# A change to a kernel

A Trainium2 kernel in Tile for eight cores. Each change is traced through the code before it is run; then its result is given, and at the end why.

## The inputs

From the reference program:

~~~python
kernel_name = 'mk_decoder_postln_d1_seqx_r4_2cbf70'
~~~

The reference program's inputs, by name, type and shape, before any split over the cores:

~~~text
x: bfloat16 [32, 256, 256]
ctx_1024: bfloat16 [32, 77, 256]
L0_attn_time_decay: bfloat16 [256]
L0_attn_time_first: bfloat16 [256]
L0_attn_time_mix_k: bfloat16 [1, 1, 256]
L0_attn_time_mix_v: bfloat16 [1, 1, 256]
L0_attn_time_mix_r: bfloat16 [1, 1, 256]
L0_attn_Wk: bfloat16 [256, 256]
L0_attn_Wv: bfloat16 [256, 256]
L0_attn_Wr: bfloat16 [256, 256]
L0_attn_Wo: bfloat16 [256, 256]
L0_xattn_Wq: bfloat16 [256, 256]
L0_xattn_Wk: bfloat16 [256, 256]
L0_xattn_Wv: bfloat16 [256, 256]
L0_xattn_Wo: bfloat16 [256, 256]
L0_xattn_q_norm_w: bfloat16 [16]
L0_xattn_k_norm_w: bfloat16 [16]
L0_ffn_w_gate: bfloat16 [1024, 256]
L0_ffn_w_up: bfloat16 [1024, 256]
L0_ffn_w_down: bfloat16 [256, 1024]
~~~

## The kernel

This version passes the check below. Lines that stand in the diff are not repeated here, as marked.

~~~python
from contextlib import ExitStack
import ml_dtypes
import numpy as np
import concourse.bass as bass
from concourse import mybir
DT = mybir.dt
AF = mybir.ActivationFunctionType
OP = mybir.AluOpType
AX = mybir.AxisListType
BF, F16, F32 = DT.bfloat16, DT.float16, DT.float32
CORE = ("core_a", "core_b", "hbm")
NB, T, C, S, H, D = 4, 256, 256, 77, 16, 16
NT = NB * T
INNER = 1024
MAGIC = 1536.0
NEG = -1.0e38
JC = [128, 128, 128, 128, 104]
def input_shard_spec():
# ... lines 19 to 43 stand in the diff
        fr = theta ** (-np.arange(0, D, 2, dtype=np.float32) / D)
        ang = fr[f][:, None].astype(np.float32) * np.arange(n, dtype=np.float32)[None]
        return np.cos(ang), np.sin(ang) * sgn
    qc, qs = trig(T, 32.0)
    kc, ks = trig(S, 1000.0)
    rep = np.zeros((128, 256), np.float32)
    for o in range(128):
        rep[o % 16, o] = 1.0
# ... lines 52 to 82 stand in the diff
        tc.sbuf_pool(name="work", bufs=2) as wp,
        tc.psum_pool(name="ps", bufs=1) as pp,
        ExitStack() as stack,
    ):
        raw_scope = ExitStack()
# ... lines 88 to 212 stand in the diff
            for b in range(2):
# ... lines 214 to 250 stand in the diff
            rd = wp.tile([128, 512], BF, name="rd")
# ... lines 252 to 270 stand in the diff
                ps = bank((128, 2, 256))
                for q in range(2):
                    i = 2 * pair + q
                    for kb in range(2):
                        mm(ps[:, q, :], lhs(kb, i), wt[:, kb, :], kb == 0, False)
                    for kb in range(2):
# ... lines 277 to 293 stand in the diff
                    PE.transpose(ps[:, 128 * i:128 * i + 128], xn[:, i, 128 * cb:128 * cb + 128], K("ident"))
                A.copy(x1T[:, half, cb, :], ps[:])
# ... lines 296 to 308 stand in the diff
        nws = cp.tile([128, 2, 2], F32, name="nws")
        V.tensor_copy(nws[:], nps[:])
        qcw = cp.tile([128, 2, 256], BF, name="qcw")
        V.tensor_scalar(qcw[:, 0, :], K("qc"), nws[:, 0, 0:1], None, OP.mult)
        V.tensor_scalar(qcw[:, 1, :], K("qs"), nws[:, 1, 0:1], None, OP.mult)
# ... lines 314 to 325 stand in the diff
            ss = bank()
            mm(ss[:, 0:n], K("blk"), sq[:, 0:n], True, True)
            lq = wp.tile([128, 512], F32, name="lq", bufs=1)
            A.activation(lq[:, 0:n], ss[:, 0:n], AF.Ln, bias=epsln[:, 1:2])
            rq = wp.tile([128, 512], BF, name="rq")
            A.activation(rq[:, 0:n], lq[:, 0:n], AF.Exp, scale=-0.5)
            r1 = wp.tile([128, 512], BF, name="r1")
            r2 = wp.tile([128, 512], BF, name="r2")
            def v3(ap):
# ... lines 335 to 361 stand in the diff
            ps = bank2((128, NB, 256))
            for b in range(NB):
# ... lines 364 to 385 stand in the diff
        V.reciprocal(winv[:], wmean[:])
# ... lines 387 to 422 stand in the diff
                b = half * 2 + i // 2
                for g in range(2):
                    ps = bank2()
                    for q in range(2):
                        mm(ps[:, q, 0:4 * S], qr[:, g, 128 * i:128 * i + 128],
                           kblk[:, g, b, 4 * q:4 * q + 4, :], True, True)
                    V.tensor_reduce(mxs[:, i, 8 * g:8 * g + 8].rearrange("p (a h) -> p a h", a=2),
                                    ps[:, :, 0:4 * S].rearrange("p a (h s) -> p a h s", h=4), AX.X, OP.max)
            mps = bank((16, 512), BF)
            for i in range(4):
                PE.transpose(mps[:, 128 * i:128 * i + 128], mxs[:, i, :], K("ident"))
            mxT = wp.tile([16, 512], BF, name="mxT")
            V.tensor_copy(mxT[:], mps[:])
            for bi in range(2):
                b = half * 2 + bi
                ts = slice(256 * bi, 256 * bi + 256)
                pt = wp.tile([128, 2, 5, 256], BF, name="pt")
                p4 = bank((128, 2, 256))
                for g in range(2):
                    ps = bank2((128, 4, 256))
                    kf = kblk[:, g, b, :, :].rearrange("p h s -> p (h s)")
                    for j in range(5):
                        nr = JC[j]
                        dst = ps[:, j, :] if j < 4 else p4[0:nr, g, :]
                        mm(dst, kf[:, 128 * j:128 * j + nr], qr[:, g, ts], True, False)
                        mm(dst, K("neg", 640 * g + 128 * j, nr, 16), mxT[:, ts], False, True)
                    A.activation(pt[:, g, 0:4, :], ps[:], AF.Exp)
                A.activation(pt[0:104, :, 4, :], p4[0:104], AF.Exp)
                nm = bank((128, 2, 256))
                dn = bank((128, 2, 256))
# ... lines 453 to 471 stand in the diff
            rs = lp.tile([128, 4], F32, name="rs")
# ... lines 473 to 480 stand in the diff
                    PE.transpose(ps[:, cb, 128 * i:128 * i + 128], xq[:, i, 128 * cb:128 * cb + 128], id16[:])
            A.activation(xqT[:], ps[:], AF.Identity, bias=negm[:])
            gsc = lp.tile([128, 4], F32, name="gsc")
# ... lines 484 to 491 stand in the diff
                for dst, w_ in ((gp, wg), (up, wu)):
                    for n in range(2):
                        for kb in range(2):
# ... lines 495 to 501 stand in the diff
                V.tensor_reduce(ah[:, 0:1], hh[:], AX.X, OP.max, apply_absolute_value=True)
                V.tensor_scalar(ah[:, 1:2], ah[:, 0:1], usc[:, i:i + 1], 1e-5, OP.mult, OP.max)
                V.tensor_scalar(ah[:, 1:2], ah[:, 1:2], 1.0 / 127.0, None, OP.mult)
                V.reciprocal(ah[:, 2:3], ah[:, 1:2])
# ... lines 506 to 512 stand in the diff
                hT = lp.tile([128, 8, 128], BF, name="hT")
                A.activation(hT[:].rearrange("p a t -> p (a t)"), hps[:], AF.Identity, bias=negm[:])
# ... lines 515 to 538 stand in the diff
~~~

## The check

Each version is built for the chip and then run in the instruction-level simulator with its race detector on. The run must end, and the outputs must be finite and agree with the reference within bounds. A version can fail by a data race, a semaphore race, a deadlock, NaN or inf, wrong values, a read of memory that it has not written, or a refusal by the build. The simulator fills memory that was never written with NaN and refuses most reads of bytes that still belong to an earlier tile. Tile gives a tile its slot at its first write; tiles of one tag take their slots in the order in which the code first writes them, while other ready work may be reordered; a deadlock over slots is found when the kernel is built. The race detector takes semaphore waits and drains, with what follows from them, as order. Queue order serves between TensorE's matmuls and transposes, except in the row-tile case below; on another engine it does not order a compute instruction's write after an earlier compute instruction's read, whatever the distance. It also counts as data races, when nothing orders them, two engines on one PSUM bank and 32-partition quadrant, reads included; two matmuls from different row tiles of one tiling mode into one bank and quadrant; and two Pool instructions in which different Q7 cores both read or both write the same 16 partitions, the cores being counted from each operand's start partition. A wait on an engine's compute instruction covers its earlier compute instructions. Most reads of SBUF or PSUM bytes last written under another tensor's name are refused, padding included.

## Change 1, to the kernel above

~~~diff
--- before.py
+++ after.py
@@ -19,25 +19,19 @@
     return {"x": (CORE, None, None), "ctx_1024": (CORE, None, None)}
 def _tables():
     ident = np.eye(128, dtype=np.float32)
-    part = np.zeros((128, 128), np.float32)
-    for o in range(128):
-        part[(o // 16) * 16 + (o % 16 + 8) % 16, o] = 1.0
     blk = np.zeros((128, 128), np.float32)
+    hm = np.zeros((128, 8), np.float32)
     for o in range(128):
         blk[(o // 16) * 16:(o // 16) * 16 + 16, o] = 1.0 / D
+        hm[o, o // 16] = 1.0
     onesblk = np.zeros((128, 5, 128), np.float32)
     neg = np.zeros((16, 2, 640), np.float32)
-    vmask = np.zeros((128, 5, 3), np.float32)
     for j in range(5):
         for p in range(JC[j]):
             h = (128 * j + p) // S
             onesblk[p, j, 16 * h:16 * h + 16] = 1.0
-            vmask[p, j, h - (128 * j) // S] = 1.0
             for g in range(2):
                 neg[8 * g + h, g, 128 * j + p] = -1.0
-    kmask = np.zeros((128, 2), np.float32)
-    for o in range(128):
-        kmask[o, (o // 16) % 2] = 1.0
     f = np.arange(128) % 8
     sgn = np.where((np.arange(128) % 16) < 8, -1.0, 1.0)[:, None]
     def trig(n, theta):
@@ -52,31 +46,29 @@
         rep[(o % 16 + 8) % 16, 128 + o] = 1.0
     negp = np.zeros((128, 1280), np.float32)
     negp[:16] = neg.reshape(16, 1280)
+    first = {"ident": ident, "nident": -ident}
     cols = {
-        "ident": ident, "nident": -ident, "part": part, "blk": blk,
-        "ones": onesblk.reshape(128, 640), "neg": negp,
+        "blk": blk, "ones": onesblk.reshape(128, 640), "neg": negp,
         "qc": qc, "qs": qs, "kc": kc * 0.25, "ks": ks * 0.25, "rep": rep,
     }
-    fcols = {"vmask": vmask.reshape(128, 15), "kmask": kmask,
-             "mean": np.full((128, 128), 1.0 / (INNER * C), np.float32)}
-    return cols, fcols
+    fcols = {"hm": hm, "mean": np.full((128, 128), 1.0 / (INNER * C), np.float32)}
+    return first, cols, fcols
 def kernel(tc, ins, outs):
     nc = tc.nc
     V, A, G, PE, SP = nc.vector, nc.scalar, nc.gpsimd, nc.tensor, nc.sync
-    cols, fcols = _tables()
-    off, o = {}, 0
-    for k, a in cols.items():
-        off[k] = (o, a.shape[1])
-        o += a.shape[1]
-    ctab = nc.inline_tensor(np.concatenate(list(cols.values()), 1).astype(ml_dtypes.bfloat16), name="ctab")
-    W = o
-    foff, o = {}, 0
-    for k, a in fcols.items():
-        foff[k] = (o, a.shape[1])
-        o += a.shape[1]
-    ftab = nc.inline_tensor(np.concatenate(list(fcols.values()), 1).astype(np.float32), name="ftab")
-    FW = o
+    tabs = {}
+    views = {}
+    for nm, grp, dt_ in zip(("c0", "c1", "cf"), _tables(), (ml_dtypes.bfloat16, ml_dtypes.bfloat16, np.float32)):
+        o = 0
+        for k, a in grp.items():
+            views[k] = (nm, o, a.shape[1])
+            o += a.shape[1]
+        tabs[nm] = (nc.inline_tensor(np.concatenate(list(grp.values()), 1).astype(dt_), name="tab_" + nm), o)
     h16 = nc.inline_tensor(np.eye(128, dtype=np.float16), name="ident16")
+    def nosync(after, before, why):
+        tc.add_manual_dep(after.ins, before.ins.name,
+                          mybir.DependencyInfo(mybir.DependencyClass.NoSync, mybir.DependencyReason.DATA),
+                          reason=why)
     with (
         nc.allow_low_precision(reason="bf16 intermediates"),
         tc.sbuf_pool(name="const", bufs=1) as cp,
@@ -88,125 +80,122 @@
         rp = raw_scope.enter_context(tc.sbuf_pool(name="raw", bufs=1))
         def mm(out, lhsT, rhs, start, stop):
             return PE.matmul(out, lhsT, rhs, start=start, stop=stop, skip_group_check=True)
-        def bank(shape=(128, 512), dt=F32, tag="b", bufs=4):
-            return pp.tile(list(shape), dt, tag=tag, bufs=bufs, name="ps_" + tag)
-        def bank2(shape=(128, 2, 512), tag="bb", bufs=2):
-            return pp.tile(list(shape), F32, tag=tag, bufs=bufs, name="ps_" + tag)
-        xt = rp.tile([128, 8, 256], BF, name="xt")
-        SP.dma_start(out=xt[:], in_=ins["x"][:, :, :].rearrange("b (a p) c -> p (b a) c", p=128))
-        ct = cp.tile([128, W], BF, name="ct")
-        A.dma_start(out=ct[:], in_=ctab[:, :])
-        ft = cp.tile([128, FW], F32, name="ft")
-        A.dma_start(out=ft[:], in_=ftab[:, :])
+        def bank(shape=(128, 512), dt=F32):
+            return pp.tile(list(shape), dt, tag="b", bufs=4, name="ps_b")
+        def bank2(shape=(128, 2, 512)):
+            return pp.tile(list(shape), F32, tag="bb", bufs=2, name="ps_bb")
+        A.preload_act_table_set("sigmoid_and_others")
+        vrow = cp.tile([10, 128], BF, name="vrow")
+        for i, nm in enumerate(("time_mix_k", "time_mix_v", "time_mix_r", "time_decay", "time_first")):
+            src = ins["L0_attn_" + nm]
+            src = src[0, 0, :] if nm.startswith("time_mix") else src[:]
+            A.dma_start(out=vrow[2 * i:2 * i + 2, :], in_=src.rearrange("(a p) -> a p", p=128))
+        tiles = {}
+        for nm, dt_ in (("c0", BF), ("c1", BF), ("cf", F32)):
+            t = cp.tile([128, tabs[nm][1]], dt_, name="t_" + nm)
+            A.dma_start(out=t[:], in_=tabs[nm][0][:, :])
+            tiles[nm] = t
         id16 = cp.tile([128, 128], F16, name="id16")
         A.dma_start(out=id16[:], in_=h16[:, :])
+        nw = cp.tile([16, 2], BF, name="nw")
+        A.dma_start(out=nw[:, 0:1], in_=ins["L0_xattn_q_norm_w"][:].rearrange("(p o) -> p o", o=1))
+        A.dma_start(out=nw[:, 1:2], in_=ins["L0_xattn_k_norm_w"][:].rearrange("(p o) -> p o", o=1))
         def K(name, a=0, n=None, p=128):
-            b, w = off[name]
-            return ct[0:p, b + a:b + a + (w if n is None else n)]
-        def KF(name, a=0, n=1, p=128):
-            b, _ = foff[name]
-            return ft[0:p, b + a:b + a + n]
-        sqw = {}
-        for nm in ("L0_attn_Wr", "L0_attn_Wk", "L0_attn_Wv", "L0_attn_Wo", "L0_xattn_Wk", "L0_xattn_Wv", "L0_xattn_Wq", "L0_xattn_Wo"):
-            t = rp.tile([128, 2, 256], BF, name="w" + nm)
-            SP.dma_start(out=t[:], in_=ins[nm][:, :].rearrange("(a p) c -> p a c", p=128))
-            sqw[nm] = t
-        vecs = cp.tile([128, 5, 2], BF, name="vecs")
-        for i, nm in enumerate(("time_mix_k", "time_mix_v", "time_mix_r")):
-            G.dma_start(out=vecs[:, i, :], in_=ins["L0_attn_" + nm][0, 0, :].rearrange("(a p) -> p a", p=128))
-        for i, nm in enumerate(("time_decay", "time_first")):
-            G.dma_start(out=vecs[:, 3 + i, :], in_=ins["L0_attn_" + nm][:].rearrange("(a p) -> p a", p=128))
-        nw = cp.tile([16, 2], BF, name="nw")
-        G.dma_start(out=nw[:, 0:1], in_=ins["L0_xattn_q_norm_w"][:].rearrange("(p o) -> p o", o=1))
-        G.dma_start(out=nw[:, 1:2], in_=ins["L0_xattn_k_norm_w"][:].rearrange("(p o) -> p o", o=1))
-        cx = rp.tile([128, 4, 256], BF, name="cx")
-        SP.dma_start(out=cx[0:S], in_=ins["ctx_1024"][:, :, :].rearrange("b s c -> s b c"))
+            nm, b, w = views[name]
+            return tiles[nm][0:p, b + a:b + a + (w if n is None else n)]
+        xT = cp.tile([128, 2, NT], BF, name="xT")
+        xf = ins["x"][:, :, :].rearrange("b t c -> (b t) c")
+        def load_x(half):
+            SP.dma_start_transpose(out=xT[:, :, 512 * half:512 * half + 512], in_=xf[512 * half:512 * half + 512, :])
+        wT = {}
+        def load_w(nm, pool):
+            t = pool.tile([128, 2, 256], BF, name="wt_" + nm)
+            SP.dma_start_transpose(out=t[:], in_=ins["L0_" + nm][:, :])
+            wT[nm] = t
+        load_w("attn_Wr", rp)
+        load_x(0)
+        load_w("attn_Wk", rp)
+        load_w("attn_Wv", rp)
+        load_x(1)
+        load_w("attn_Wo", cp)
+        cx = rp.tile([128, 2, 320], BF, name="cx")
+        cx2 = rp.tile([128, 2, 16], BF, name="cx2")
+        cf = ins["ctx_1024"][:, :, :].rearrange("b s c -> (b s) c")
+        SP.dma_start_transpose(out=cx[:, :, 0:304], in_=cf[0:304, :])
+        SP.dma_start_transpose(out=cx2[:], in_=cf[292:308, :])
+        for nm in ("Wk", "Wv", "Wq", "Wo"):
+            load_w("xattn_" + nm, cp)
         ffw = {}
         for nm in ("gate", "up"):
-            t = rp.tile([128, 8, 256], BF, name="w" + nm)
-            SP.dma_start(out=t[:], in_=ins["L0_ffn_w_" + nm][:, :].rearrange("(a p) c -> p a c", p=128))
+            t = rp.tile([128, 2, 1024], BF, name="w" + nm)
+            SP.dma_start_transpose(out=t[:], in_=ins["L0_ffn_w_" + nm][:, :])
             ffw[nm] = t
-        t = rp.tile([128, 2, 1024], BF, name="wdown")
-        SP.dma_start(out=t[:], in_=ins["L0_ffn_w_down"][:, :].rearrange("(a p) c -> p a c", p=128))
+        t = rp.tile([128, 8, 256], BF, name="wdown")
+        SP.dma_start_transpose(out=t[:], in_=ins["L0_ffn_w_down"][:, :])
         ffw["down"] = t
+        vps = bank((128, 10), BF)
+        PE.transpose(vps[:], vrow[:], K("ident", 0, 10, 10))
         vf = cp.tile([128, 5, 2], F32, name="vf")
-        V.tensor_copy(vf[:], vecs[:])
+        V.tensor_copy(vf[:].rearrange("p a b -> p (a b)"), vps[:])
         om = cp.tile([128, 3, 2], F32, name="om")
         V.tensor_scalar(om[:], vf[:, 0:3, :], -1.0, 1.0, OP.mult, OP.add)
         epsln = cp.tile([128, 2], F32, name="epsln")
         V.memset(epsln[:, 0:1], 1e-5)
         V.memset(epsln[:, 1:2], 1e-6)
-        xT = cp.tile([128, 2, NB, 257], BF, name="xT")
-        V.memset(xT[:, :, :, 0:1], 0.0)
-        def load_xT(half):
-            for cb in range(2):
-                ps = bank((128, 2, 256), BF)
-                for i in range(4):
-                    PE.transpose(ps[:, i // 2, 128 * (i % 2):128 * (i % 2) + 128],
-                                 xt[:, half * 4 + i, 128 * cb:128 * cb + 128], K("ident"))
-                V.tensor_copy(xT[:, cb, half * 2:half * 2 + 2, 1:257], ps[:])
-        def wT(nm, perm="ident"):
-            ps = bank((128, 2, 256), BF)
-            for cb in range(2):
-                for ob in range(2):
-                    PE.transpose(ps[:, cb, 128 * ob:128 * ob + 128],
-                                 sqw[nm][:, ob, 128 * cb:128 * cb + 128], K(perm))
-            return ps
+        negm = cp.tile([128, 1], F32, name="negm")
+        V.memset(negm[:], -MAGIC)
         mixw = {}
         def mix_weight(key, i):
-            ps = wT("L0_attn_W" + key)
+            src = wT["attn_W" + key]
             t = cp.tile([128, 2, 2, 256], BF, name="mw" + key)
             for cb in range(2):
-                V.tensor_scalar(t[:, 0, cb, :], ps[:, cb, :], vf[:, i, cb:cb + 1], None, OP.mult)
-                A.activation(t[:, 1, cb, :], ps[:, cb, :], AF.Copy, scale=om[:, i, cb:cb + 1])
+                V.tensor_scalar(t[:, 0, cb, :], src[:, cb, :], vf[:, i, cb:cb + 1], None, OP.mult)
+                V.tensor_scalar(t[:, 1, cb, :], src[:, cb, :], om[:, i, cb:cb + 1], None, OP.mult)
             mixw[key] = t
-        def plain_weight(nm, name, perm="ident", eng="a"):
-            ps = wT(nm, perm)
-            t = cp.tile([128, 2, 256], BF, name=name)
-            if eng == "a":
-                A.copy(t[:], ps[:])
-            else:
-                V.tensor_copy(t[:], ps[:])
-            return t
-        load_xT(0)
-        mix_weight("r", 2)
-        mix_weight("k", 0)
-        mix_weight("v", 1)
-        load_xT(1)
+        for i, key in ((2, "r"), (0, "k"), (1, "v")):
+            mix_weight(key, i)
         sig = cp.tile([128, 2, 2, 512], BF, name="sig")
-        def project(key, half, cb):
-            ps = bank()
-            n = 0
-            for sh in range(2):
-                for kb in range(2):
-                    mm(ps[:].rearrange("p (b t) -> p b t", b=2),
-                       mixw[key][:, sh, kb, 128 * cb:128 * cb + 128],
-                       xT[:, kb, half * 2:half * 2 + 2, 1 - sh:257 - sh], n == 0, n == 3)
-                    n += 1
-            return ps
+        def b2(ap):
+            return ap.rearrange("p (b t) -> p b t", b=2)
+        def project(key, half, cb, ps):
+            w_ = mixw[key]
+            cs = slice(128 * cb, 128 * cb + 128)
+            for kb in range(2):
+                mm(ps, w_[:, 0, kb, cs], xT[:, kb, 512 * half:512 * half + 512], kb == 0, False)
+            for kb in range(2):
+                mm(b2(ps)[:, :, 1:256], w_[:, 1, kb, cs],
+                   b2(xT[:, kb, 512 * half:512 * half + 512])[:, :, 0:255], False, kb == 1)
+        sigs = []
         for half in range(2):
             for cb in range(2):
-                ps = project("r", half, cb)
-                A.activation(sig[:, half, cb, :], ps[:], AF.Sigmoid)
+                ps = bank()
+                project("r", half, cb, ps[:])
+                sigs.append(A.activation(sig[:, half, cb, :], ps[:], AF.Sigmoid))
+        set6 = A.preload_act_table_set("natural_log_exp_and_others")
+        for s_ in sigs:
+            nosync(set6, s_, "table set switch")
+        stack.enter_context(tc.issue_after(set6.ins))
         wdec = cp.tile([128, 2], F32, name="wdec")
         A.activation(wdec[:], vf[:, 3, :], AF.Exp)
         V.tensor_scalar(wdec[:], wdec[:], -1.0, None, OP.mult)
-        pbuf = [cp.tile([128, 2, 257], BF, name="pbuf%d" % i) for i in range(2)]
-        aab = [cp.tile([128, 2, 257], BF, name="aab%d" % i) for i in range(2)]
-        bbb = [cp.tile([128, 2, 257], BF, name="bbb%d" % i) for i in range(2)]
-        for i in range(2):
+        pbuf = [cp.tile([128, 2, 257], BF, name="pbuf%d" % i) for i in range(4)]
+        aab = [cp.tile([128, 513], BF, name="aab%d" % i) for i in range(4)]
+        bbb = [cp.tile([128, 513], BF, name="bbb%d" % i) for i in range(4)]
+        for i in range(4):
             G.memset(pbuf[i][:, :, 0:1], NEG)
-            G.memset(aab[i][:, :, 0:1], 0.0)
-            G.memset(bbb[i][:, :, 0:1], 0.0)
+            G.memset(aab[i][:, 0:1], 0.0)
+            G.memset(bbb[i][:, 0:1], 0.0)
         yT = cp.tile([128, 2, 2, 512], BF, name="yT")
-        def b2(ap):
-            return ap.rearrange("p (b t) -> p b t", b=2)
         def wkv(half, cb):
             u = vf[:, 4, cb:cb + 1]
             w = wdec[:, cb:cb + 1]
-            P, aa, bb = pbuf[cb], aab[cb], bbb[cb]
-            kps = project("k", half, cb)
-            vps = project("v", half, cb)
+            i = half * 2 + cb
+            P, aa, bb = pbuf[i], aab[i], bbb[i]
+            ka = bank2()
+            kps, a1 = ka[:, 0, :], ka[:, 1, :]
+            project("k", half, cb, kps)
+            vps = bank()
+            project("v", half, cb, vps[:])
             vt = wp.tile([128, 512], BF, name="vt")
             v = vt[:]
             A.copy(v, vps[:])
@@ -214,37 +203,35 @@
                 V.tensor_tensor_scan(P[:, b, 1:257], w.to_broadcast([128, 256]), kps[:, 256 * b:256 * b + 256],
                                      NEG, OP.add, OP.max)
             M = wp.tile([128, 2, 256], BF, name="M")
-            V.scalar_tensor_tensor(M[:], b2(kps[:]), u, P[:, :, 0:256], OP.add, OP.max)
-            a1 = bank()
-            a1v = b2(a1[:])
+            V.scalar_tensor_tensor(M[:], b2(kps), u, P[:, :, 0:256], OP.add, OP.max)
+            a1v = b2(a1)
+            kv_ = b2(kps)
             mm(a1v, K("ident"), P[:, :, 0:256], True, False)
             mm(a1v, K("nident"), P[:, :, 1:257], False, True)
             e1b = wp.tile([128, 512], F32, name="e1b")
-            A.activation(e1b[:], a1[:], AF.Exp, bias=w)
-            mm(b2(kps[:]), K("nident"), P[:, :, 1:257], False, True)
+            A.activation(e1b[:], a1, AF.Exp, bias=w)
+            mm(kv_, K("nident"), P[:, :, 1:257], False, True)
             e2b = wp.tile([128, 512], BF, name="e2b")
-            A.activation(e2b[:], kps[:], AF.Exp)
+            A.activation(e2b[:], kps, AF.Exp)
             mm(a1v, K("ident"), P[:, :, 1:257], False, False)
             mm(a1v, K("nident"), M[:], False, True)
-            mm(b2(kps[:]), K("ident"), P[:, :, 1:257], False, False)
-            mm(b2(kps[:]), K("nident"), M[:], False, True)
+            mm(kv_, K("ident"), P[:, :, 1:257], False, False)
+            mm(kv_, K("nident"), M[:], False, True)
             e1 = wp.tile([128, 512], BF, name="e1")
-            A.activation(e1[:], a1[:], AF.Exp)
+            A.activation(e1[:], a1, AF.Exp)
             e2 = wp.tile([128, 512], BF, name="e2")
-            A.activation(e2[:], kps[:], AF.Exp, bias=u)
+            A.activation(e2[:], kps, AF.Exp, bias=u)
             kv = wp.tile([128, 512], BF, name="kv")
             V.tensor_tensor(kv[:], e2b[:], v, OP.mult)
-            for b in range(2):
-                sl = slice(256 * b, 256 * b + 256)
-                V.tensor_tensor_scan(aa[:, b, 1:257], e1b[:, sl], kv[:, sl], 0.0, OP.mult, OP.add)
-                V.tensor_tensor_scan(bb[:, b, 1:257], e1b[:, sl], e2b[:, sl], 0.0, OP.mult, OP.add)
+            V.tensor_tensor_scan(bb[:, 1:513], e1b[:], e2b[:], 0.0, OP.mult, OP.add)
+            V.tensor_tensor_scan(aa[:, 1:513], e1b[:], kv[:], 0.0, OP.mult, OP.add)
             num = wp.tile([128, 512], BF, name="num")
             den = wp.tile([128, 512], BF, name="den")
             ev = wp.tile([128, 512], BF, name="ev")
             G.tensor_tensor(ev[:], e2[:], v, OP.mult)
-            V.tensor_tensor(b2(den[:]), b2(e1[:]), bb[:, :, 0:256], OP.mult)
+            V.tensor_tensor(den[:], e1[:], bb[:, 0:512], OP.mult)
             V.tensor_tensor(den[:], den[:], e2[:], OP.add)
-            V.tensor_tensor(b2(num[:]), b2(e1[:]), aa[:, :, 0:256], OP.mult)
+            V.tensor_tensor(num[:], e1[:], aa[:, 0:512], OP.mult)
             V.tensor_tensor(num[:], num[:], ev[:], OP.add)
             ld = wp.tile([128, 512], F32, name="ld")
             A.activation(ld[:], den[:], AF.Ln)
@@ -252,19 +239,23 @@
             A.activation(rd[:], ld[:], AF.Exp, scale=-1.0)
             G.tensor_tensor(num[:], num[:], sig[:, half, cb, :], OP.mult)
             V.tensor_tensor(yT[:, half, cb, :], num[:], rd[:], OP.mult)
-        woT = plain_weight("L0_attn_Wo", "woT")
         def stats(src, st, i):
             s6 = wp.tile([128, 6], F32, name="s6", bufs=4)
             V.bn_stats(s6[:], src)
             V.bn_aggr(st[:, i, :], s6[:])
-        def rstd_of(st, n):
-            l = wp.tile([128, n], F32, name="lnv")
-            A.activation(l[:], st[:, :, 1], AF.Ln, bias=epsln[:, 0:1])
+        def norm_scale(st, n, act):
             r = wp.tile([128, n], F32, name="rstd", bufs=4)
-            A.activation(r[:], l[:], AF.Exp, scale=-0.5)
-            return r
+            if act:
+                l = wp.tile([128, n], F32, name="lnv")
+                A.activation(l[:], st[:, :, 1], AF.Ln, bias=epsln[:, 0:1])
+                A.activation(r[:], l[:], AF.Exp, scale=-0.5)
+            else:
+                G.tensor_scalar(r[:], st[:, :, 1], 1e-5, -0.5, OP.add, OP.pow)
+            nm = wp.tile([128, n], F32, name="nmr", bufs=4)
+            V.scalar_tensor_tensor(nm[:], st[:, :, 0], -1.0, r[:], OP.mult, OP.mult)
+            return r, nm
         x1T = cp.tile([128, 2, 2, 512], BF, name="x1T")
-        def residual_norm(half, lhs, wt, res):
+        def residual_norm(half, lhs, wt, res, act):
             st = wp.tile([128, 4, 2], F32, name="st")
             pss = []
             for pair in range(2):
@@ -277,17 +268,15 @@
                         mm(ps[:, q, 128 * kb:128 * kb + 128], res(kb, i), K("ident"), False, kb == 1)
                     stats(ps[:, q, :], st, i)
                 pss.append(ps)
-            r = rstd_of(st, 4)
+            r, nm = norm_scale(st, 4, act)
             xn = wp.tile([128, 4, 256], BF, name="xn")
             for i in range(4):
-                V.tensor_scalar(xn[:, i, :], pss[i // 2][:, i % 2, :], st[:, i, 0:1], r[:, i:i + 1],
-                                OP.subtract, OP.mult)
+                A.activation(xn[:, i, :], pss[i // 2][:, i % 2, :], AF.Identity, scale=r[:, i:i + 1],
+                             bias=nm[:, i:i + 1])
             return xn
         def attn_out(half):
-            def xres(kb, i):
-                b = half * 2 + i // 2
-                return xT[:, kb, b, 1 + 128 * (i % 2):129 + 128 * (i % 2)]
-            xn = residual_norm(half, lambda kb, i: yT[:, half, kb, 128 * i:128 * i + 128], woT, xres)
+            xn = residual_norm(half, lambda kb, i: yT[:, half, kb, 128 * i:128 * i + 128], wT["attn_Wo"],
+                               lambda kb, i: xT[:, kb, 512 * half + 128 * i:512 * half + 128 * i + 128], True)
             for cb in range(2):
                 ps = bank((128, 512), BF)
                 for i in range(4):
@@ -296,13 +285,11 @@
         for half in range(2):
             for cb in range(2):
                 wkv(half, cb)
+        G.tensor_copy(cx[:, :, 304:308], cx2[:, :, 12:16])
         cxT = cp.tile([128, 2, NB, 3, S], BF, name="cxT")
         for cb in range(2):
-            ps = bank((128, NB, 128), BF)
-            for b in range(NB):
-                PE.transpose(ps[:, b, 0:S], cx[0:S, b, 128 * cb:128 * cb + 128], K("ident", 0, S, S))
             for r in range(3):
-                A.copy(cxT[:, cb, :, r, :], ps[:, :, 0:S])
+                V.tensor_copy(cxT[:, cb, :, r, :], cx[:, cb, 0:308].rearrange("p (b s) -> p b s", b=NB))
         nps = bank((128, 2, 2))
         mm(nps[:, 0, :], K("rep", 0, 128, 16), nw[:], True, True)
         mm(nps[:, 1, :], K("rep", 128, 128, 16), nw[:], True, True)
@@ -314,12 +301,13 @@
         kcw = cp.tile([128, 2, S], BF, name="kcw")
         V.tensor_scalar(kcw[:, 0, :], K("kc"), nws[:, 0, 1:2], None, OP.mult)
         V.tensor_scalar(kcw[:, 1, :], K("ks"), nws[:, 1, 1:2], None, OP.mult)
-        wqT = plain_weight("L0_xattn_Wq", "wqT")
-        wqpT = plain_weight("L0_xattn_Wq", "wqpT", "part")
-        wkT = plain_weight("L0_xattn_Wk", "wkT")
-        wkpT = plain_weight("L0_xattn_Wk", "wkpT", "part")
-        wvT = plain_weight("L0_xattn_Wv", "wvT")
-        wxoT = plain_weight("L0_xattn_Wo", "wxoT")
+        wP = {}
+        for nm in ("Wk", "Wq"):
+            t = cp.tile([128, 32, 2, 8], BF, name="wp_" + nm)
+            s_ = wT["xattn_" + nm][:].rearrange("p a (h x e) -> p (a h) x e", x=2, e=8)
+            for x_ in range(2):
+                G.tensor_copy(t[:, :, x_, :], s_[:, :, 1 - x_, :])
+            wP[nm] = t[:].rearrange("p (a h) x e -> p a (h x e)", a=2)
         def rope(ps, psp, n, tab, nb, per, out):
             sq = wp.tile([128, 512], BF, name="sq")
             A.activation(sq[:, 0:n], ps, AF.Square)
@@ -335,27 +323,24 @@
                 return ap.rearrange("p (b t) -> p b t", b=nb)
             V.tensor_tensor(v3(r1[:, 0:n]), v3(ps), tab[:, 0:1, :].to_broadcast([128, nb, per]), OP.mult)
             V.tensor_tensor(v3(r2[:, 0:n]), v3(psp), tab[:, 1:2, :].to_broadcast([128, nb, per]), OP.mult)
-            V.tensor_tensor(r1[:, 0:n], r1[:, 0:n], r2[:, 0:n], OP.add)
+            G.tensor_tensor(r1[:, 0:n], r1[:, 0:n], r2[:, 0:n], OP.add)
             V.tensor_tensor(out, r1[:, 0:n], rq[:, 0:n], OP.mult)
         kblk = cp.tile([128, 2, NB, 8, S], BF, name="kblk")
-        G.memset(kblk[:], 0.0)
         for g in range(2):
             pk = bank()
             pkp = bank()
+            gs = slice(128 * g, 128 * g + 128)
             for kb in range(2):
-                mm(pk[:, 0:NB * S], wkT[:, kb, 128 * g:128 * g + 128], cxT[:, kb, :, 0, :], kb == 0, kb == 1)
+                mm(pk[:, 0:NB * S], wT["xattn_Wk"][:, kb, gs], cx[:, kb, 0:308], kb == 0, kb == 1)
             for kb in range(2):
-                mm(pkp[:, 0:NB * S], wkpT[:, kb, 128 * g:128 * g + 128], cxT[:, kb, :, 0, :], kb == 0, kb == 1)
+                mm(pkp[:, 0:NB * S], wP["Wk"][:, kb, gs], cx[:, kb, 0:308], kb == 0, kb == 1)
             kr = wp.tile([128, NB * S], BF, name="kr")
             rope(pk[:, 0:NB * S], pkp[:, 0:NB * S], NB * S, kcw, NB, S, kr[:])
-            for q in range(4):
-                for par in range(2):
-                    pr = slice(32 * q, 32 * q + 32)
-                    V.tensor_scalar(kblk[pr, g, :, 2 * q + par, :],
-                                    kr[pr, :].rearrange("p (b s) -> p b s", b=NB),
-                                    ft[pr, foff["kmask"][0] + par:foff["kmask"][0] + par + 1], None, OP.mult)
+            for h in range(8):
+                (V if g == 0 else G).tensor_scalar(
+                    kblk[:, g, :, h, :], kr[:, :].rearrange("p (b s) -> p b s", b=NB),
+                    K("hm", h, 1), 1.0, OP.mult, OP.mult)
         vblk = cp.tile([128, 5, 2, NB, 128], BF, name="vblk")
-        G.memset(vblk[:], 0.0)
         for j in range(5):
             nr = JC[j]
             o0 = (128 * j) % S
@@ -364,22 +349,17 @@
                 for kb in range(2):
                     mm(ps[0:nr, b, :],
                        cxT[:, kb, b, :, :].rearrange("p r s -> p (r s)")[:, o0:o0 + nr],
-                       wvT[:, kb, :], kb == 0, kb == 1)
-            h0 = (128 * j) // S
-            for h in range(h0, (128 * j + nr - 1) // S + 1):
-                for g in range(2):
-                    A.activation(vblk[0:nr, j, g, :, 16 * h:16 * h + 16],
-                                 ps[0:nr, :, 128 * g + 16 * h:128 * g + 16 * h + 16],
-                                 AF.Copy, scale=KF("vmask", 3 * j + h - h0, 1, nr))
+                       wT["xattn_Wv"][:, kb, :], kb == 0, kb == 1)
+            V.tensor_tensor(vblk[0:nr, j], ps[0:nr].rearrange("p b (g c) -> p g b c", g=2),
+                            K("ones", 128 * j, 128, nr).rearrange("p (o q c) -> p o q c", o=1, q=1)
+                            .to_broadcast([nr, 2, NB, 128]), OP.mult)
         asum = cp.tile([128, 3], F32, name="asum")
         junk = rp.tile([128, 2048], BF, name="junk")
-        flat = {"gate": ffw["gate"][:].rearrange("p a c -> p (a c)"),
-                "up": ffw["up"][:].rearrange("p a c -> p (a c)"),
-                "down": ffw["down"][:].rearrange("p a c -> p (a c)")}
+        flat = {nm: ffw[nm][:].rearrange("p a c -> p (a c)") for nm in ffw}
         for i, nm in enumerate(("gate", "up", "down")):
             A.activation(junk[:], flat[nm], AF.Abs, accum_out=asum[:, i:i + 1])
         mps = bank((128, 4))
-        mm(mps[:, 0:3], KF("mean", 0, 128), asum[:], True, True)
+        mm(mps[:, 0:3], K("mean"), asum[:], True, True)
         wmean = cp.tile([128, 3], F32, name="wmean")
         V.tensor_scalar(wmean[:], mps[:, 0:3], 1e-5, None, OP.max)
         winv = cp.tile([128, 3], F32, name="winv")
@@ -387,36 +367,23 @@
         wg = cp.tile([128, 2, 1024], BF, name="wg")
         wu = cp.tile([128, 2, 1024], BF, name="wu")
         wd = cp.tile([128, 8, 256], BF, name="wd")
-        negm = cp.tile([128, 1], F32, name="negm")
-        V.memset(negm[:], -MAGIC)
-        for i, nm in enumerate(("gate", "up", "down")):
+        for i, (nm, dst) in enumerate((("gate", wg), ("up", wu), ("down", wd))):
             t = rp.tile([128, 2048], F16, name="tern", bufs=2)
-            V.tensor_scalar(t[:], flat[nm], winv[:, i:i + 1], MAGIC, OP.mult, OP.add)
-            V.tensor_scalar(t[:], t[:], MAGIC + 1.0, MAGIC - 1.0, OP.min, OP.max)
-            for half in range(2):
-                ps = bank((128, 1024), F16)
-                for q in range(8):
-                    if nm == "down":
-                        kb = half * 4 + q // 2
-                        src = t[:, (q % 2) * 1024 + 128 * kb:(q % 2) * 1024 + 128 * kb + 128]
-                    else:
-                        src = t[:, 256 * q + 128 * half:256 * q + 128 * half + 128]
-                    PE.transpose(ps[:, 128 * q:128 * q + 128], src, id16[:])
-                if nm == "down":
-                    dst = wd[:, 4 * half:4 * half + 4, :].rearrange("p a c -> p (a c)")
-                else:
-                    dst = (wg if nm == "gate" else wu)[:, half, :]
-                A.activation(dst, ps[:], AF.Identity, bias=negm[:])
+            G.tensor_scalar(t[:], flat[nm], winv[:, i:i + 1], MAGIC, OP.mult, OP.add)
+            G.tensor_scalar(t[:], t[:], MAGIC + 1.0, MAGIC - 1.0, OP.min, OP.max)
+            G.tensor_scalar(dst[:].rearrange("p a c -> p (a c)"), t[:], -MAGIC, 1.0, OP.add, OP.mult)
         attT = cp.tile([128, 2, 2, 512], BF, name="attT")
+        last_exp = []
         def xattn(half):
             qr = wp.tile([128, 2, 512], BF, name="qr")
             for g in range(2):
                 pq = bank()
                 pqp = bank()
+                gs = slice(128 * g, 128 * g + 128)
                 for kb in range(2):
-                    mm(pq[:], wqT[:, kb, 128 * g:128 * g + 128], x1T[:, half, kb, :], kb == 0, kb == 1)
+                    mm(pq[:], wT["xattn_Wq"][:, kb, gs], x1T[:, half, kb, :], kb == 0, kb == 1)
                 for kb in range(2):
-                    mm(pqp[:], wqpT[:, kb, 128 * g:128 * g + 128], x1T[:, half, kb, :], kb == 0, kb == 1)
+                    mm(pqp[:], wP["Wq"][:, kb, gs], x1T[:, half, kb, :], kb == 0, kb == 1)
                 rope(pq[:], pqp[:], 512, qcw, 2, 256, qr[:, g, :])
             mxs = wp.tile([128, 4, 16], BF, name="mxs")
             for i in range(4):
@@ -453,19 +420,31 @@
                 for g in range(2):
                     for j in range(5):
                         nr = JC[j]
-                        mm(nm[:, g, :], vblk[0:nr, j, g, b, :], pt[0:nr, g, j, :], j == 0, j == 4)
+                        mm(dn[:, g, :], K("ones", 128 * j, 128, nr), pt[0:nr, g, j, :], j == 0, j == 4)
                 for g in range(2):
                     for j in range(5):
                         nr = JC[j]
-                        mm(dn[:, g, :], K("ones", 128 * j, 128, nr), pt[0:nr, g, j, :], j == 0, j == 4)
+                        mm(nm[:, g, :], vblk[0:nr, j, g, b, :], pt[0:nr, g, j, :], j == 0, j == 4)
                 ld = wp.tile([128, 2, 256], F32, name="lda", bufs=1)
                 A.activation(ld[:], dn[:], AF.Ln)
-                A.activation(ld[:], ld[:], AF.Exp, scale=-1.0)
+                last_exp.append(A.activation(ld[:], ld[:], AF.Exp, scale=-1.0))
                 V.tensor_tensor(attT[:, half, :, ts], nm[:], ld[:], OP.mult)
-        osb = cp.tile([128, 8, 256], BF, name="osb")
-        def ffn(half):
-            x2 = residual_norm(half, lambda kb, i: attT[:, half, kb, 128 * i:128 * i + 128], wxoT,
-                               lambda kb, i: x1T[:, half, kb, 128 * i:128 * i + 128])
+        for half in range(2):
+            attn_out(half)
+        for half in range(2):
+            xattn(half)
+        silu_set = A.preload_act_table_set("silu_and_others")
+        for e in last_exp:
+            nosync(silu_set, e, "table set switch")
+        raw_scope.close()
+        lp = stack.enter_context(tc.sbuf_pool(name="late", bufs=2, reuse_waits="tile"))
+        PIECES = ((0, 2), (2, 2), (4, 2), (6, 1), (7, 1))
+        every = [lp.tile([128, 8, 256 * n], BF, name="every%d" % k, bufs=1) for k, (_, n) in enumerate(PIECES)]
+        osb = [cp.tile([128, 256 * n], BF, name="osb%d" % k) for k, (_, n) in enumerate(PIECES)]
+        ov = outs[0][:, :, :].rearrange("(r b) (h p) c -> p r (b h) c", r=8, p=128)
+        def ffn(half, cc):
+            x2 = residual_norm(half, lambda kb, i: attT[:, half, kb, 128 * i:128 * i + 128], wT["xattn_Wo"],
+                               lambda kb, i: x1T[:, half, kb, 128 * i:128 * i + 128], False)
             am = lp.tile([128, 4], F32, name="am")
             V.tensor_reduce(am[:], x2[:], AX.X, OP.max, apply_absolute_value=True)
             V.tensor_scalar(am[:], am[:], 1e-5, 1.0 / 127.0, OP.max, OP.mult)
@@ -473,8 +452,8 @@
             V.reciprocal(rs[:], am[:])
             xq = lp.tile([128, 4, 256], F16, name="xq", bufs=1)
             for i in range(4):
-                V.tensor_scalar(xq[:, i, :], x2[:, i, :], rs[:, i:i + 1], MAGIC, OP.mult, OP.add)
-            xqT = lp.tile([128, 2, 512], BF, name="xqT", bufs=1)
+                G.tensor_scalar(xq[:, i, :], x2[:, i, :], rs[:, i:i + 1], MAGIC, OP.mult, OP.add)
+            xqT = lp.tile([128, 2, 512], BF, name="xqT")
             ps = bank((128, 2, 512), F16)
             for cb in range(2):
                 for i in range(4):
@@ -484,8 +463,6 @@
             V.tensor_scalar(gsc[:], am[:], wmean[:, 0:1], None, OP.mult)
             usc = lp.tile([128, 4], F32, name="usc")
             V.tensor_scalar(usc[:], am[:], wmean[:, 1:2], None, OP.mult)
-            z = lp.tile([128, 4, 256], F32, name="z", bufs=1)
-            st = lp.tile([128, 4, 2], F32, name="st3")
             for i in range(4):
                 gp = bank2()
                 up = bank2()
@@ -495,7 +472,8 @@
                             mm(dst[:, n, :], xqT[:, kb, 128 * i:128 * i + 128],
                                w_[:, kb, 512 * n:512 * n + 512], kb == 0, kb == 1)
                 sg = lp.tile([128, 1024], BF, name="sg")
-                A.activation(sg[:], gp[:].rearrange("p a c -> p (a c)"), AF.Silu, scale=gsc[:, i:i + 1])
+                nosync(A.activation(sg[:], gp[:].rearrange("p a c -> p (a c)"), AF.Silu, scale=gsc[:, i:i + 1]),
+                       silu_set, "table set switch")
                 hh = lp.tile([128, 1024], BF, name="hh")
                 V.tensor_tensor(hh[:], sg[:], up[:].rearrange("p a c -> p (a c)"), OP.mult)
                 ah = lp.tile([128, 4], F32, name="ah")
@@ -506,7 +484,7 @@
                 V.tensor_scalar(ah[:, 2:3], ah[:, 2:3], usc[:, i:i + 1], None, OP.mult)
                 V.tensor_scalar(ah[:, 3:4], ah[:, 1:2], wmean[:, 2:3], None, OP.mult)
                 hq = lp.tile([128, 1024], F16, name="hq")
-                V.tensor_scalar(hq[:], hh[:], ah[:, 2:3], MAGIC, OP.mult, OP.add)
+                G.tensor_scalar(hq[:], hh[:], ah[:, 2:3], MAGIC, OP.mult, OP.add)
                 hps = bank((128, 1024), F16)
                 for q in range(8):
                     PE.transpose(hps[:, 128 * q:128 * q + 128], hq[:, 128 * q:128 * q + 128], id16[:])
@@ -515,24 +493,23 @@
                 dp = bank((128, 256))
                 for q in range(8):
                     mm(dp[:], hT[:, q, :], wd[:, q, :], q == 0, q == 7)
-                V.scalar_tensor_tensor(z[:, i, :], dp[:], ah[:, 3:4], x2[:, i, :], OP.mult, OP.add)
-                stats(z[:, i, :], st, i)
-            r = rstd_of(st, 4)
-            for i in range(4):
-                V.tensor_scalar(osb[:, half * 4 + i, :], z[:, i, :], st[:, i, 0:1], r[:, i:i + 1],
-                                OP.subtract, OP.mult)
-        raw_scope.close()
-        lp = stack.enter_context(tc.sbuf_pool(name="late", bufs=2, reuse_waits="tile"))
-        for half in range(2):
-            attn_out(half)
-            xattn(half)
-            ffn(half)
-        every = lp.tile([128, 8, 8 * 256], BF, name="every", bufs=1)
-        with tc.collective(replica_groups=[list(range(8))], shared_outs=[every[:]], sems=1) as cc:
-            (recv,) = cc.sems
-            inc = cc.remote_dma_broadcast_einops(every[:], osb[:].rearrange("p a c -> p (a c)"), remote_sem=recv,
-                                                 repeat="R p f -> S p R f")
-            cc.wait_inc(recv, inc, acquire=[every[:]])
-        ov = outs[0][:, :, :].rearrange("(r b) (h p) c -> p r (b h) c", r=8, p=128)
-        for r in range(8):
-            SP.dma_start(out=ov[:, r, :, :], in_=every[:, r, :].rearrange("p (a c) -> p a c", a=8))
+                z = lp.tile([128, 256], F32, name="z", bufs=3)
+                st = lp.tile([128, 1, 2], F32, name="st3")
+                V.scalar_tensor_tensor(z[:], dp[:], ah[:, 3:4], x2[:, i, :], OP.mult, OP.add)
+                stats(z[:], st, 0)
+                r, nm = norm_scale(st, 1, False)
+                ti = half * 4 + i
+                k = [a <= ti < a + n for a, n in PIECES].index(True)
+                a, n = PIECES[k]
+                G.tensor_scalar(osb[k][:, 256 * (ti - a):256 * (ti - a) + 256], z[:], r[:], nm[:], OP.mult, OP.add)
+                if ti == a + n - 1:
+                    recv = cc.sems[k]
+                    inc = cc.remote_dma_broadcast_einops(every[k][:], osb[k][:], remote_sem=recv,
+                                                         repeat="R p f -> S p R f")
+                    cc.wait_inc(recv, inc, acquire=[every[k][:]])
+                    SP.dma_start(out=ov[:, :, a:a + n, :] if n > 1 else ov[:, :, a, :],
+                                 in_=every[k][:].rearrange("p r (a c) -> p r a c", a=n) if n > 1 else every[k][:])
+        with tc.collective(replica_groups=[list(range(8))], shared_outs=[e[:] for e in every],
+                           sems=len(PIECES)) as cc:
+            for half in range(2):
+                ffn(half, cc)
~~~

### Trace

1. The diff, in order.
- Tables: `part`, `vmask`, `kmask` go; `hm` [128,8] comes; three tables `c0`, `c1`, `cf`.
- PSUM: tag `b` with 4 slots of one bank, tag `bb` with 2 slots of two banks, as before.
- Loads: `vrow` by ACT DMA; x, ctx and all weight matrices by `SP.dma_start_transpose`; `cx` is [128,2,320] plus `cx2`.
- `xT` loses its pad column; `project` accumulates the shifted term into columns 1 to 255.
- `pbuf`, `aab`, `bbb`: 2 buffers each become 4; the scans of `aa` and `bb` run over 512 columns.
- `norm_scale` returns `r, nm` (new tag `nmr`); `xn` is made on ACT.
- `wP` replaces the permuted weights; `kblk` and `vblk` are masked whole.
- Ternary weights go through Pool without transposes.
- Phase order: attention outputs, cross attention, then the late pool and both ffn halves; five `every` pieces, five `osb` pieces, `sems=5`; `xqT` gets two buffers and `z` three small ones.

2. `project`: is column 0 of each batch right without a zero pad? The first two matmuls write all 512 columns, with start at kb=0. The next two add to `[:, :, 1:256]` from `[:, :, 0:255]`. For t=0 nothing is added, which equals the earlier zero column; t=255 adds input 254. Correct, and the added columns already have their bits set.

3. `V.tensor_tensor_scan(aa[:, 1:513], e1b[:], kv[:], ...)`: does batch 1 inherit batch 0's state? At t=0 of each batch `P[:, b, 0:1]` is NEG = -1e38, so a1 is about -1e38 and e1b is exp of that, 0. Column 257 is then 0 times a finite state plus kv. In `num`, e1 at that place is likewise 0, multiplying `aa[:,256]`. The reset comes from the data, so the values hold.

4. wkv PSUM: `kps` is the first bank of `ka` and `a1` the second, two separate zero regions. `mm(a1v, K("ident"), ..., True, False)` clears only the second. Total 4 + 2*2 = 8 banks.

5. ctx transposes: 304 = 19*16 rows, then rows 292 to 307. Rows 304 to 307 are `cx2` columns 12 to 15, copied into `cx[:, :, 304:308]`. Columns 308 to 319 are never read. Block offsets 640 B and 32 B are multiples of 32. All transposes come from SP, one stream, with 2-byte elements, as the Trainium skill's DMA page on the X-bar transpose requires.

6. Masks: `hm[o, o//16]=1`, and h from 0 to 7 writes every `kblk[:, g, :, h, :]`; head 0 keeps partitions 0 to 15, head 7 keeps 112 to 127. `vblk[0:nr, j]` is multiplied by `ones`, in which row p of block j has ones over 16h to 16h+15; for j=4 rows 104 to 127 remain unwritten, and its reader takes `vblk[0:nr, ...]`. No unwritten read.

7. `wP`: of 32 groups of 16, halves x are swapped, index (o%16+8)%16, which is what `part` did. Pool operands `cx`, `r1`, `xq`, `hh` and `z` are all SBUF. `G.tensor_scalar(dst..., -MAGIC, 1.0, ...)` reads F16 integers near 1536, exact there. No PSUM operand reaches Pool.

8. Space. Pools `const` and `work` stay open while `late` is open; `raw` is closed first. Could the sum be near the limit? Bytes per partition, each slot padded to 32.
const: vrow 256, t_c0 512, t_c1 2970*2 → 5952, t_cf 544, id16 256, nw 32, xT 4096, five weights 5120, vf/om/epsln/negm 160, mw 6144, sig 4096, wdec 32, pbuf+aab+bbb 12*1056 = 12672, yT 4096, x1T 4096, cxT 3712, nws 32, qcw 1024, kcw 320, wp_ 2048, kblk 9856, vblk 10240, asum/wmean/winv 96, wg/wu/wd 12288, attT 4096, osb 4096. Sum 95872.

9. work. Two buffers each: vt 1024, M 1024, e1b 2048, seven of 1024 (e2b, e1, e2, kv, num, den, ev) 7168, ld 2048, rd 1024, xn 2048, sq 1024, rq/r1/r2 3072, kr 640, qr 2048, mxs 128, mxT 1024, pt 5120: 29440, doubled 58880. Single: lq 2048, lda 2048. Small: s6 128, lnv 64, rstd 128, nmr 128, st 64. Sum 63488.

10. late. every 4096*8 = 32768, xq 2048, xqT 2*2048 = 4096, sg, hh, hq, hT 4*4096 = 16384, z 3*1024 = 3072, am/rs/gsc/usc/ah 320, st3 64. Sum 58752. Total 95872 + 63488 + 58752 = 218112.

11. The limit: the Trainium skill's SBUF page gives 224 KiB active less 16 KiB of descriptor scratch, about 208 KiB. The total is about 5,300 bytes over. Does the same count admit the passing version? Its const is 89664 (ct 6720, ft 608, id16 256, xT 4128, three recurrence sets 6336, seven transposed weights 7168, rest as above), its work 63360, its late 57728 (xqT 2048, z 4096). Total 210752, about 2,100 under. So the method agrees with the passing version, and growth is 6208 + 128 + 1024 = 7360 bytes, more than the room of about 2,100.

12. Could something give the bytes back? `raw_scope.close()` frees raw, whose place late takes; raw itself (weights 3072, ctx 1344, ffn 12288, junk 4096, tern 8192, 28992) is smaller than late, so late sets the peak. `pbuf`, `aab`, `bbb` have distinct names in a one-buffer pool, hence no sharing. `osb` moves into pieces with no change in sum. `reuse_waits="tile"` concerns waits on reused memory and is not seen to shrink a pool. Nothing printed reduces the peak.

13. Remaining places. The table switch is tied by `nosync(set6, s_, ...)` for all four sigmoids and by the Silu edges. Each piece has its own `cc.sems[k]`: tiles 0-1, 2-3, 4-5, 6, 7, and its own `every[k]`, acquired before the output DMA. Piece 4 stores `ov[:, :, 7, :]` from [128,8,256]; shapes match. No `cc.sems[k]` is shared between pieces.

14. Weighing: the arithmetic changes close. The riskiest new item is the SBUF peak, which the fourfold recurrence buffers and the second `xqT` push 5 KiB beyond the usable 208 KiB. That would be met when pool `late` is placed, before any simulation and on every schedule. The remaining doubt is whether the builder's capacity and padding are exactly as counted. The forecast is a refusal by the build for lack of SBUF space.

Verdict before the run: the build refuses it (chance of passing: 17 in 100).

### Result

The version was refused by the build.

~~~text
AssertionError: tensor_scalar on nc.gpsimd: op0=add and op1=pow must each be one of bypass, add, subtract, mult, max, min, is_equal, is_gt, is_ge, is_le, is_lt, the Pool engine's TENSOR_SCALAR op set (neuron-cc: NCC_IXCG966 "Instruction engine check failed (Pool)"; a bit-vector op pair is a Vector-engine-only form there, NCC_IBIR766). not_equal and the bit-vector ops run on nc.vector.tensor_scalar; divide, pow, mod and abs_max on neither engine's tensor_scalar
~~~

## Trying a fix

The message names op0=add with op1=pow in a Pool `tensor_scalar`. The only printed line with that pair is the `else` arm of `norm_scale`, reached from `residual_norm(..., False)` in `ffn` and from `norm_scale(st, 1, False)`; the change wrote it to keep Ln and Exp out of the silu phase. The message excludes pow from both engines' `tensor_scalar`, so moving the line to V does not help. An inverse root without ACT is needed: Heron steps s = 0.5*s + 0.5*v/s, then a reciprocal. Going back to the ACT arm would undo the intent. The refusal comes while `ffn` is traced, so the space excess of step 11, about 5,300 bytes, may still be hidden. `pbuf`, `aab` and `bbb`, 12672 bytes, are used only in `wkv`, before `raw_scope.close()`; they can live in `rp`.

~~~diff
--- before.py
+++ after.py
@@ -179,7 +179,7 @@
         A.activation(wdec[:], vf[:, 3, :], AF.Exp)
         V.tensor_scalar(wdec[:], wdec[:], -1.0, None, OP.mult)
-        pbuf = [cp.tile([128, 2, 257], BF, name="pbuf%d" % i) for i in range(4)]
-        aab = [cp.tile([128, 513], BF, name="aab%d" % i) for i in range(4)]
-        bbb = [cp.tile([128, 513], BF, name="bbb%d" % i) for i in range(4)]
+        pbuf = [rp.tile([128, 2, 257], BF, name="pbuf%d" % i) for i in range(4)]
+        aab = [rp.tile([128, 513], BF, name="aab%d" % i) for i in range(4)]
+        bbb = [rp.tile([128, 513], BF, name="bbb%d" % i) for i in range(4)]
         for i in range(4):
             G.memset(pbuf[i][:, :, 0:1], NEG)
@@ -251,5 +251,14 @@
                 A.activation(r[:], l[:], AF.Exp, scale=-0.5)
             else:
-                G.tensor_scalar(r[:], st[:, :, 1], 1e-5, -0.5, OP.add, OP.pow)
+                v_ = wp.tile([128, n], F32, name="nrv")
+                V.tensor_scalar(v_[:], st[:, :, 1], 1e-5, None, OP.add)
+                h_ = wp.tile([128, n], F32, name="nrh")
+                V.tensor_scalar(h_[:], v_[:], 0.5, 0.5, OP.mult, OP.add)
+                q_ = wp.tile([128, n], F32, name="nrq")
+                for _ in range(12):
+                    V.reciprocal(q_[:], h_[:])
+                    V.scalar_tensor_tensor(q_[:], q_[:], 0.5, v_[:], OP.mult, OP.mult)
+                    V.scalar_tensor_tensor(h_[:], h_[:], 0.5, q_[:], OP.mult, OP.add)
+                V.reciprocal(r[:], h_[:])
             nm = wp.tile([128, n], F32, name="nmr", bufs=4)
             V.scalar_tensor_tensor(nm[:], st[:, :, 0], -1.0, r[:], OP.mult, OP.mult)
~~~

No pow remains, and the new operations are forms that V already runs here. Twelve steps after the start value cover variances from 1e-5 to about 2.6e5. Three small tags add 192 bytes; moving the recurrence tiles leaves 218112 + 192 - 12672 = 205632 bytes with `late` open, under about 212,800, while `raw` grows to 41664, below `late`. The broadcast, `cc.wait_inc` and store lines, never traced before, and races in the new schedule are the remaining risk. Chance of passing: 66 in 100.

The patched version was refused by the build.

~~~text
ValueError: Unable to balance aps with more than 3 dims for APs out and every0_1079 with shapes [128, 8, 2, 256] and [128, 16, 1, 256]; aps [[256, 128], [262144, 8], [32768, 2], [1, 256]] and [[4096, 128], [256, 16], [1, 1], [1, 256]]
Generated at kernel.py:519
ant_traceback:   File "test.py", line 546, in test_kernel
_ret = kernel(tc, ins, outs)
File "kernel.py", line 524, in kernel
ffn(half, cc)
File "kernel.py", line 519, in ffn
SP.dma_start(out=ov[:, :, a:a + n, :] if n > 1 else ov[:, :, a, :],
[cut]
~~~

### A second try, on top of the first

The run shows that the pow fault is gone: tracing now passes `norm_scale` and reaches the first output store, a fault which the first one hid. The message gives `APs out` as [128, 8, 2, 256], with steps 262144 over ranks and 32768 over the two token tiles, and `every0_1079` as [128, 16, 1, 256], whose rank and tile dims have merged into one of step 256. The change's `SP.dma_start` for a piece with n = 2 therefore needs partition, rank, tile and column, four dims where the build balances three; the rank and tile steps of `out` cannot merge, since 2 * 32768 is not 262144. The traceback's end is cut. A repair has to drop one dim: one store per token tile keeps `PIECES`, the broadcasts and the waits, and leaves partition, rank and column. Pieces 0, 1 and 2 share the slip and the cure.

~~~diff
--- before.py
+++ after.py
@@ -517,6 +517,7 @@
                                                          repeat="R p f -> S p R f")
                     cc.wait_inc(recv, inc, acquire=[every[k][:]])
-                    SP.dma_start(out=ov[:, :, a:a + n, :] if n > 1 else ov[:, :, a, :],
-                                 in_=every[k][:].rearrange("p r (a c) -> p r a c", a=n) if n > 1 else every[k][:])
+                    for q in range(n):
+                        SP.dma_start(out=ov[:, :, a + q, :],
+                                     in_=every[k][:, :, 256 * q:256 * q + 256])
         with tc.collective(replica_groups=[list(range(8))], shared_outs=[e[:] for e in every],
                            sems=len(PIECES)) as cc:
~~~

Each store now has [128, 8, 256] on both sides, three dims with a contiguous last one, and the two stores of a piece write different token tiles. Both read `every[k]` after the acquired count. The eight stores cover tiles 0 to 7 once. The space count is untouched at 205632 bytes. What remains is that the simulation of the five collective pieces has not yet been reached. Chance of passing: 72 in 100.

The patched version passed the check.

The run confirms that both refusals are gone; the patched version was not run on a chip. It cures both faults. It gives up the single Pool instruction for 39 Vector instructions per call, and one store per piece for one per token tile. The move to `rp`, where `sig` could also go, was not tested alone. "are used only in `wkv`" is false: `G.memset` writes all three before it.

## Why change 1 failed

What an instruction accepts is set per engine and per operation; the first message prints that set. Before the change `rstd_of` took its inverse root through `AF.Ln` and `AF.Exp`, as `rope` does in both versions, so no power reached a `tensor_scalar`.

The second rule comes from the second message: the build balances access patterns of at most three dims. The earlier stores went rank by rank, which left partition, tile and column. The change took all ranks in one store and so added a dim wherever a piece has two tiles.

On a chip. The build refuses this version, so no program exists and nothing reaches a chip.

The trace in hindsight. The outcome was reached by a wrong cause: step 14 blames "lack of SBUF space". Step 14 is also false in "the arithmetic changes close". Step 7 was the place to find the first fault; it tested Pool operands for memory and never tested their operations. `norm_scale` was listed in step 1, but no step examined its Pool line. Step 13 compared shapes for piece 4, which has one tile, and passed over the two-tile pieces.

The sums recount as written: 95872 + 63488 + 58752 = 218112, which is about 5,300 over the limit, and 210752 for the passing kernel. No run confirms or refutes that shortage: both refusals came from other rules, and the patched version stands about 7,200 under the limit by the same count. The limit of 208 KiB is the one that the Trainium skill's SBUF page gives; whether the builder's capacity and padding are exactly as counted was not tested.

To carry over. When a change moves elementwise work to the Pool engine or fuses two operations into one `tensor_scalar`, check each operation name against the set that this instruction accepts there, as well as the operands' memory. When it merges several DMAs into one, count the dims that remain on both sides for every piece size.
